# A change to a kernel

A Trainium2 kernel in raw Bass. Each change is traced through the code before it is run; then its result is given, and at the end why.

## The inputs

From the reference program:

~~~python
kernel_name = 'mk_conv_seq_d1_conv_nhwc192_r4_ff4c45'
~~~

The reference program's inputs, by name, type and shape:

~~~text
x: float32 [16, 56, 56, 48]
L0_conv_norm1_g: float32 [48]
L0_conv_norm1_b: float32 [48]
L0_conv_qkv_w: float32 [48, 144]
L0_conv_qkv_b: float32 [144]
L0_conv_rpb_table: float32 [169, 6]
L0_conv_proj_w: float32 [48, 48]
L0_conv_proj_b: float32 [48]
L0_conv_norm2_g: float32 [48]
L0_conv_norm2_b: float32 [48]
L0_conv_fc1_w: float32 [48, 192]
L0_conv_fc1_b: float32 [192]
L0_conv_fc2_w: float32 [192, 48]
L0_conv_fc2_b: float32 [48]
~~~

## The kernel

This version passes the check below. Parts that the changes do not touch are left out, as marked.

~~~python
import numpy as np
import concourse.bass as bass
from concourse import mybir
from contextlib import ExitStack
B, H, W, C = 16, 56, 56, 48
WS, SS, NH = 7, 3, 6
N = WS * WS
HD = C // NH
HID = 4 * C
# ... lines 10 to 15 stand in the diff
CH = 7
PT = TOK // CH
HALF = TOK // 2
PAIRS = UW // 2
G, HP = 2, 3
# ... lines 21 to 31 stand in the diff
SB = SQ * SQ
SM = 4096.0
SV = 64.0
SO = 256.0
LOGP = 8 * float(np.log(2.0))
WQ = 0
WK = FULL
WV = 2 * FULL
WF1 = WV + C
WF1B = WF1 + FULL
WP = WF1B + 2 * FULL
WCOLS = WP + C
HTOK = 4 * PT
GW = HTOK + FULL - PT
TLAG = 3
PLAG = 5
def exists(u):
    return not isinstance(u, int) or 0 <= u < UNITS
def done(u):
    return min(max(u + 1, 0), UNITS) if isinstance(u, int) else u + 1
def wait(engine, semaphore, value):
    if not (isinstance(value, int) and value <= 0):
        engine.wait_ge(semaphore, value)
def t_pair(t, slot):
    return (t - 1, slot - TLAG) if slot >= TLAG else (t - 2, slot - TLAG + PAIRS)
def v_pair(t, slot):
    return (t - 1, slot - PLAG) if slot >= PLAG else (t - 2, slot - PLAG + PAIRS)
def lin_at(t, k):
    if not isinstance(t, int):
# ... lines 61 to 67 stand in the diff
    with ctx:
        def sb(name, shape, dt, within=ctx):
            return within.enter_context(nc.sbuf_tensor(name, shape, dt))
        def sem(name):
            return ctx.enter_context(nc.semaphore(name))
# ... lines 73 to 82 left out
        xtok = sb("xtok", [PT, CH, FULL], f16)
        wh = sb("wh", [HL, WCOLS], f16)
        wl = sb("wl", [HL, WCOLS], f16)
        w2h = sb("w2h", [128, 3, C], f16)
        w2l = sb("w2l", [128, 3, C], f16)
        b2t = sb("b2t", [PT, C], f32)
        idt = sb("idt", [FULL, FULL], f16)
        banks = [ctx.enter_context(nc.psum_tensor(f"bank{i}", [128, 512], f32)) for i in range(7)]
        psT = ctx.enter_context(nc.psum_tensor("psT", [128, 1024], f16))
        lin, sc, st, po = banks[0], banks[1:3], banks[3:5], banks[5:7]
        s_x = [sem(f"x_loaded{i}") for i in range(2)]
        s_const = sem("constants_loaded")
        s_prep = sem("weights_prepared")
# ... lines 96 to 107 left out
        s_xtp = sem("x_transposed")
        s_xT = sem("xT_ready")
        s_lin = sem("lin_full")
        s_linfree = sem("lin_free")
        s_high = sem("qk_high_ready")
# ... lines 113 to 119 stand in the diff
        s_mtp = sem("m_transposed")
        s_mT = sem("mT_ready")
        s_mrow = sem("m_rows_written")
        s_st = sem("tscores_full")
# ... lines 124 to 131 left out
        s_OT = sem("OT_ready")
        s_pads = sem("mlp_pads_ready")
        s_h = sem("hidden_full")
        s_g = sem("gelu_ready")
        s_gl = sem("gelu_low_ready")
        s_x1b = sem("x1_with_bias")
# ... lines 138 to 144 stand in the diff
            nc.vector.tensor_reduce(ssum[:, :], x_of(u), AX.X, ALU.add).then_inc(s_sum, 1)
        def ln_mean(dve, n):
            dve.wait_ge(s_sum, n)
            nc.vector.tensor_scalar(nmean[:, :], ssum[:, :], -1.0 / C, None, ALU.mult).then_inc(s_mean, 1)
        def ln_centre(pool, u, par, n):
            wait(pool, s_xn, n - 2)
            pool.wait_ge(s_mean, n)
            nc.gpsimd.tensor_tensor(xc[par][:, :, :], x_of(u), nmean[:, :].unsqueeze(2).to_broadcast([PT, CH, C]),
                                    ALU.add).then_inc(s_xc, 1)
        def ln_square(act, par, n):
            wait(act, s_sqsum, n - 1)
            act.wait_ge(s_xc, n)
            nc.scalar.activation(sq[:, :, :], xc[par][:, :, :], ACT.Square).then_inc(s_sq, 1)
        def ln_sum_squares(dve, n):
            dve.wait_ge(s_sq, n)
            wait(dve, s_var, n - 1)
            nc.vector.tensor_reduce(sqsum[:, :], sq[:, :, :], AX.X, ALU.add).then_inc(s_sqsum, 1)
        def ln_variance(dve, n):
            dve.wait_ge(s_sqsum, n)
            nc.vector.tensor_scalar(var[:, :], sqsum[:, :], 1.0 / C, EPS, ALU.mult, ALU.add).then_inc(s_var, 1)
        def ln_rsqrt(pool, n):
            wait(pool, s_xn, n - 1)
            pool.wait_ge(s_var, n)
            nc.gpsimd.tensor_tensor(rstd[:, :], var[:, :], mhalf[:, :], ALU.pow).then_inc(s_pow, 1)
        def ln_scale(pool, par, n):
            wait(pool, s_xlo, n - 1)
            pool.wait_ge(s_pow, n + 1)
            nc.gpsimd.tensor_tensor(xn[:, :, :], xc[par][:, :, :], rstd[:, :].unsqueeze(2).to_broadcast([PT, CH, C]),
                                    ALU.mult).then_inc(s_xn, 1)
        def ln_high(act, n):
            act.wait_ge(s_xn, n)
            wait(act, s_xtp, n - 1)
            nc.scalar.activation(xtok[:, :, 0:C], xn[:, :, :], ACT.Copy, scale=SX).then_inc(s_xhi, 1)
        def ln_low(dve, n):
            dve.wait_ge(s_xhi, n)
            nc.vector.scalar_tensor_tensor(xtok[:, :, C:2 * C], xn[:, :, :], SX, xtok[:, :, 0:C],
                                           ALU.mult, ALU.subtract).then_inc(s_xlo, 1)
        def x_transposes(pe, n):
            pe.wait_ge(s_xlo, n)
            for c in range(CH):
                i = nc.tensor.transpose(psT[:, c * PT:(c + 1) * PT], xtok[:, c, :], idt[0:PT, 0:PT])
            i.then_inc(s_xtp, 1)
        actx = ExitStack()
        ctx.enter_context(actx)
        def sba(name, shape, dt):
            return sb(name, shape, dt, actx)
        w32 = sba("w32", [HL, WCOLS], f32)
# ... lines 192 to 218 stand in the diff
        rsum = sba("rsum", [AP_, 2, 4 * HP * 2 * G], f32)
        on = sba("on", [AP_, PAIRS, C], f32)
        otok = sba("otok", [AP_, PAIRS, FULL], f16)
        OT = sba("OT", [HL, TOK + FULL - PT], f16)
        def v_src(w, g):
            return lin[w * GP:w * GP + N, 0:PAIRS * C].rearrange("p (a g d) -> p a g d", g=G, d=HD)[:, :, g, :]
        def v_dst(V, par, w, g):
            return V[par][g * GP:g * GP + N, w, :, :, g * CP:g * CP + HD].rearrange("p a h d -> p (a h) d")
# ... lines 227 to 245 left out
        @block.sync
        def _(sp):
            def load(u, par):
                wait(sp, s_x[par], 8 * (u - par))
# ... lines 250 to 271 stand in the diff
            nc.gpsimd.memset(mhalf[:, :], -0.5).then_inc(s_pow, 1)
            pool.wait_ge(s_pow, 1)
            def step(t, par, late):
                def low(u, p):
                    pool.wait_ge(s_exp, PAIRS * u + p + 1)
                    nc.gpsimd.tensor_tensor(pl[p % 4][:, :, :, 0:N].rearrange("p a w n -> p w a n"), p32[p % 4][:, :, :, :],
                                            ph[p % 4][:, :, :, 0:N].rearrange("p a w n -> p w a n"),
                                            ALU.subtract).then_inc(s_pl, 1)
                for s in range(PAIRS):
# ... lines 281 to 283 left out
                    if exists(t + 2):
                        if s == 1:
                            ln_centre(pool, t + 2, par, t + 3)
                        if s == 3:
# ... lines 288 to 307 stand in the diff
        @block.scalar
# ... lines 309 to 319 stand in the diff
                    for w in range(2):
                        for g in range(G):
                            i = nc.scalar.activation(v_dst(Vh, par, w, g), v_src(w, g), ACT.Copy, scale=SV / (SX * SWT))
                    i.then_inc(s_vhigh, 1)
                def exp(u, p):
                    act.wait_ge(s_st, PAIRS * u + p + 1)
                    wait(act, s_pv, PAIRS * u + p - 3)
                    src = st[p % 2][0:AP_, 0:2 * COLS].rearrange("p (w a n) -> p w a n", w=2, n=N)
                    nc.scalar.activation(ph[p % 4][:, :, :, 0:N].rearrange("p a w n -> p w a n"), src, ACT.Exp,
                                         scale=1.0 / SB)
                    nc.scalar.activation(p32[p % 4][:, :, :, :], src, ACT.Exp, scale=1.0 / SB).then_inc(s_exp, 1)
                for s in range(PAIRS):
# ... lines 332 to 335 left out
                    if exists(t) and s == 6:
                        v_high()
                    u, p = t_pair(t, s)
                    if exists(u):
# ... lines 340 to 361 stand in the diff
            attention_phase(act, step, prepare)
        @block.tensor
        def _(pe):
            pe.wait_ge(s_const, NCONST)
            nc.tensor.matmul(banks[0][0:HL, 0:WF1], shift[:, 0, :], w32[0:C, 0:WF1], start=True, stop=True).then_inc(s_prep_p, 1)
            nc.tensor.matmul(banks[1][0:HL, 0:WP - WF1], shift[:, 1, :], w32[0:C, WF1:WP], start=True, stop=True)\
              .then_inc(s_prep_p, 1)
            def step(t, par, late):
                def lin_free(k):
                    wait(pe, s_linfree, lin_at(t, k))
                def qk_piece(j):
                    col = (WK, WQ)[j // 2]
# ... lines 374 to 390 stand in the diff
                        src = table[:, kind:kind + 2, :]
                    else:
                        src = table[:, kind:kind + 1, :].to_broadcast([AP_, 2, COLS])
                    nc.tensor.matmul(bank[:, 0:2 * COLS].rearrange("p (w n) -> p w n", w=2), idt[0:AP_, :], src,
                                     start=start, stop=False, skip_group_check=True)
# ... lines 396 to 422 stand in the diff
                    if p == 0:
                        pe.wait_ge(s_linfree, lin_at(t, 0))
                    if p % 4 == 0:
                        wait(pe, s_norm, 2 * (u - 1) + p // 4 + 1)
                    for hp in range(HP):
                        at = (p % 4 * HP + hp) * 2 * G * CP
                        dst = po[p // 4][:, at:at + 2 * G * CP].rearrange("p (w n) -> p w n", w=2)
                        for k, (pr, v) in enumerate(((ph, Vh), (ph, Vl), (pl, Vh))):
                            i = nc.tensor.matmul(dst, pr[p % 4][:, hp, :, :].rearrange("p w n -> p (w n)"),
                                                 v[upar][:, :, p, hp, :], start=(k == 0), stop=(k == 2))
                    i.then_inc(s_pv, 1)
                for s in range(PAIRS):
# ... lines 435 to 437 left out
                    if s + 1 < PAIRS and exists(t):
                        scores(t, par, s + 1)
                    if s + 1 == PAIRS and exists(t + 1):
                        scores(t + 1, 1 - par, 0)
# ... lines 442 to 448 stand in the diff
                        for k in range(PAIRS):
                            i = nc.tensor.transpose(psT[:, k * FULL:k * FULL + AP_], otok[:, k, :], idt[0:AP_, 0:AP_])
                        i.then_inc(s_otp, 1)
                    u, p = v_pair(t, s)
# ... lines 453 to 456 left out
                    if exists(t - 3) and s == 4:
                        pe.wait_ge(s_OT, done(t - 3))
                        lin_free(4)
                        for c in range(CH):
                            tok = OT[:, c * PT:c * PT + FULL]
                            dst = lin[:, c * C:(c + 1) * C]
                            nc.tensor.matmul(dst, tok, wh[:, WP:WP + C], start=True, stop=False)
                            i = nc.tensor.matmul(dst, tok, wl[:, WP:WP + C], start=False, stop=True)
# ... lines 465 to 467 left out
                    if exists(t + 2) and s == 7:
                        wait(pe, s_mT, done(t - 1))
                        wait(pe, s_OT, done(t - 3))
                        x_transposes(pe, t + 3)
            def prepare():
                pe.wait_ge(s_prep, 1)
            attention_phase(pe, step, prepare)
        @block.vector
        def _(dve):
            chain = [0]
            def link(i):
                chain[0] += 1
# ... lines 480 to 488 stand in the diff
            nc.vector.memset(otok[:, :, HL:FULL], 0.0)
            nc.vector.memset(on[:, :, :], 0.0)
            nc.vector.memset(OT[:, TOK:TOK + FULL - PT], 0.0)
            for k in (*ph, *pl):
                nc.vector.memset(k[:, :, :, N:GP], 1.0)
            nc.vector.memset(m16[:, :], 0.0)
            flat = "p w n -> p (w n)"
# ... lines 496 to 511 stand in the diff
                    for w in range(2):
                        for g in range(G):
# ... lines 514 to 527 stand in the diff
                    sums = po[b][0:AP_, 0:4 * HP * 2 * G * CP].rearrange("p (a d) -> p a d", d=CP)[:, :, HD]
                    nc.vector.reciprocal(rsum[:, b, :], sums).then_inc(s_rsum, 1)
                def normalize(b):
                    dve.wait_ge(s_rsum, 2 * (t - 2) + b + 1)
                    for w in range(2):
                        r = slice(w * GP, w * GP + N)
                        o = po[b][r, 0:4 * HP * 2 * G * CP].rearrange("p (a w g d) -> p a w g d", w=2, g=G, d=CP)[:, :, w, :, :]
                        dst = on[r, 4 * b:4 * b + 4, :].rearrange("p a (h g d) -> p (a h) g d", g=G, d=HD)
                        rs = rsum[r, b, :].rearrange("p (a w g) -> p a w g", w=2, g=G)[:, :, w, :]
                        i = nc.vector.tensor_tensor(dst, o[:, :, :, 0:HD], rs.unsqueeze(3).to_broadcast([N, 4 * HP, G, HD]),
                                                    ALU.mult)
                    i.then_inc(s_norm, 1)
                for s in range(PAIRS):
# ... lines 541 to 551 left out
                    if exists(t + 2) and s == 3:
                        ln_variance(dve, t + 3)
                    if exists(t + 1):
                        if s == 1 or s == 2:
# ... lines 556 to 575 stand in the diff
                        dve.wait_ge(s_lin, lin_at(t, 4) + 1)
# ... lines 577 to 599 stand in the diff
                        nc.vector.tensor_tensor(otok[:, :, C:2 * C], on[:, :, :], otok[:, :, 0:C],
                                                ALU.subtract).then_inc(s_olo, 1)
            def prepare():
                dve.wait_ge(s_const, NCONST)
                dve.wait_ge(s_prep_p, 2)
                row = w32[2 * C:HL, :]
                link(nc.vector.tensor_tensor(row[:, 0:WF1], row[:, 0:WF1], banks[0][2 * C:HL, 0:WF1], ALU.add))
                link(nc.vector.tensor_tensor(row[:, WF1:WP], row[:, WF1:WP], banks[1][2 * C:HL, 0:WP - WF1], ALU.add))
                link(nc.vector.tensor_scalar(w32[0:2 * C, 0:WF1], w32[0:2 * C, 0:WF1], gain[:, 0:1], None, ALU.mult))
                link(nc.vector.tensor_scalar(w32[0:2 * C, WF1:WP], w32[0:2 * C, WF1:WP], gain[:, 1:2], None, ALU.mult))
                link(nc.vector.tensor_scalar(w32[:, WQ:WQ + FULL], w32[:, WQ:WQ + FULL], float(HD ** -0.5), None, ALU.mult))
                link(nc.vector.tensor_scalar(wh[:, :], w32[:, :], SWT, None, ALU.mult))
                link(nc.vector.scalar_tensor_tensor(wl[:, :], w32[:, :], SWT, wh[:, :], ALU.mult, ALU.subtract))
                link(nc.vector.tensor_scalar(w2h[:, :, :], w2f[:, :, :], SWT, None, ALU.mult))
                f = "p a n -> p (a n)"
                link(nc.vector.scalar_tensor_tensor(w2l[:, :, :].rearrange(f), w2f[:, :, :].rearrange(f), SWT,
                                                    w2h[:, :, :].rearrange(f), ALU.mult, ALU.subtract))
# ... lines 617 to 627 stand in the diff
        gel = sb("gel", [128, 3, HTOK], f32)
        gh = [sb(f"gh{i}", [128, 3, GW], f16) for i in range(2)]
        gl = [sb(f"gl{i}", [128, 3, GW], f16) for i in range(2)]
        ybuf = [sb(f"ybuf{i}", [PT, CH * C], f32) for i in range(2)]
# ... lines 632 to 641 left out
        def _(sp):
            def step(t, par):
                if exists(t - 1):
                    sp.wait_ge(s_yo, done(t - 1))
                    sp.dma_start(out[bass.ds(t - 1, 1), :, :].rearrange("u p n -> p (u n)"),
                                 ybuf[1 - par][:, :]).then_inc(s_store[1 - par], 16)
            mlp_phase(sp, step)
            for par in range(2):
                sp.wait_ge(s_store[par], 16 * UNITS // 2)
        @block.gpsimd
        def _(pool):
            def step(t, par):
# ... lines 654 to 659 left out
                if exists(t + 4):
                    nc.gpsimd.tensor_tensor(x_of(t + 4), x_of(t + 4), b2t[:, :].unsqueeze(1).to_broadcast([PT, CH, C]),
                                            ALU.add).then_inc(s_x1b, 1)
            mlp_phase(pool, step)
        @block.scalar
        def _(act):
            def step(t, par):
                def gelu(k):
                    act.wait_ge(s_h, 3 * t + k + 1)
                    wait(act, s_gl, 3 * (t - 1) + k + 1)
                    hb = banks[3 * par + k]
                    cols = HTOK if k == 0 else 3 * PT
                    if k == 0:
                        wait(act, s_y, t - 1)
                    for dst in (gh[par], gel):
                        i = nc.scalar.activation(dst[:, k, 0:cols], hb[:, 0:cols], ACT.Gelu, scale=1.0 / (SX * SWT))
                        if k == 2:
                            i = nc.scalar.activation(dst[0:64, k, cols:HTOK], hb[0:64, cols:HTOK], ACT.Gelu,
                                                     scale=1.0 / (SX * SWT))
# ... lines 679 to 686 left out
                if exists(t + 1):
                    act.wait_ge(s_xtp, n - 3)
                    nc.scalar.activation(hT[1 - par][:, :], psT[0:HL, 0:TOK], ACT.Copy).then_inc(s_xT, 1)
# ... lines 690 to 697 left out
        def _(pe):
            def step(t, par):
                if exists(t):
                    pe.wait_ge(s_xT, t + 1 + UNITS)
                    wait(pe, s_g, 3 * (t - 1))
                    for k in range(2):
                        lo, hi = (0, HTOK) if k == 0 else (HTOK, TOK)
                        dst = banks[3 * par + k][:, 0:hi - lo]
                        nc.tensor.matmul(dst, wh[:, WF1:WF1 + FULL], hT[par][:, lo:hi], start=True, stop=False)
                        nc.tensor.matmul(dst, wl[:, WF1:WF1 + FULL], hT[par][:, lo:hi], start=False, stop=True).then_inc(s_h, 1)
                    for k in range(2):
                        lo, hi = (0, HTOK) if k == 0 else (HTOK, TOK)
# ... lines 710 to 714 left out
                if exists(t - 1):
                    pe.wait_ge(s_gl, 3 * t)
                    wait(pe, s_yo, t - 1)
                    for c in range(CH):
                        k, at = c // 4, (c % 4) * PT
                        dst = banks[6][:, c * C:(c + 1) * C]
# ... lines 721 to 730 left out
        def _(dve):
# ... lines 732 to 735 left out
            def step(t, par):
                def split(k):
                    dve.wait_ge(s_g, 3 * t + k + 1)
                    cols = 3 * PT if k == 1 else HTOK
                    nc.vector.tensor_tensor(gl[par][:, k, 0:cols], gel[:, k, 0:cols], gh[par][:, k, 0:cols],
                                            ALU.subtract).then_inc(s_gl, 1)
# ... lines 742 to 758 left out
                if exists(t - 1):
                    dve.wait_ge(s_y, done(t - 1))
                    dve.wait_ge(s_x1b, done(t - 1))
                    wait(dve, s_store[1 - par], 8 * (t - 1 - (1 - par)))
                    nc.vector.scalar_tensor_tensor(ybuf[1 - par][:, :].rearrange("p (c n) -> p c n", n=C),
                                                   banks[6][0:PT, 0:CH * C].rearrange("p (c n) -> p c n", n=C),
                                                   1.0 / SWT, x_of(t - 1), ALU.mult, ALU.add).then_inc(s_yo, 1)
            mlp_phase(dve, step)
def _windows(x):
    x = np.roll(x, (-SS, -SS), axis=(1, 2)).reshape(B, H // WS, WS, NWX, WS, C)
    x = x.transpose(1, 0, 3, 2, 4, 5).reshape(UNITS, CH, PT, C)
    return np.ascontiguousarray(x.transpose(0, 2, 1, 3)).reshape(UNITS, PT, CH * C)
def _image(y):
    y = y.reshape(UNITS, PT, CH, C).transpose(0, 2, 1, 3).reshape(H // WS, B, NWX, WS, WS, C)
    y = y.transpose(1, 0, 3, 2, 4, 5).reshape(B, H, W, C)
    return np.ascontiguousarray(np.roll(y, (SS, SS), axis=(1, 2)))
def _weights(qkv_w, qkv_b, proj_w, proj_b, fc1_w, fc1_b):
    def stack(w, b):
        return np.concatenate([w, w, b[None]], axis=0)
# ... lines 778 to 787 stand in the diff
    w[:, WF1:WF1 + 128] = fc1[:, 0:128]
    w[:, WF1B:WF1B + 64] = fc1[:, 128:HID]
    w[:, WF1B + FULL + 64:WF1B + 2 * FULL] = fc1[:, 128:HID]
    w[:, WP:WP + C] = stack(proj_w, proj_b)
    return w
def _position_bias(table):
# ... lines 794 to 808 stand in the diff
        col = (i % WS >= WS - SS) if kind % 2 else np.zeros(N, bool)
        region = 2 * row + col
# ... lines 811 to 817 stand in the diff
    p = {k.replace("L0_conv_", ""): np.asarray(v) for k, v in inputs.items()}
    shifts = np.zeros((C, 2, HL), np.float32)
# ... lines 820 to 840 stand in the diff
        "gains": gains,
        "shifts": shifts,
# ... lines 843 to 853 stand in the diff
            for k, a in arrays.items()]
    out = nc.dram_tensor("out_y", (UNITS, PT, CH * C), mybir.dt.float32, kind="ExternalOutput").ap()
    swin_block_kernel(nc, *args, out)
    r = run_bass_kernel_spmd(nc, [{f"in_{k}": a for k, a in arrays.items()}], core_ids=[0])
    return _image(r.results[0]["out_y"])
~~~

## The check

Each version is built for the chip and then run in the instruction-level simulator with its race detector on. The run must end, and the outputs must be finite and agree with the reference within bounds. A version can fail by a data race, a semaphore race, a deadlock, NaN or inf, wrong values, a read of memory that it has not written, or a refusal by the build. The simulator fills memory that was never written with NaN and refuses most reads of bytes that still belong to an earlier tile.

## Change 1, to the kernel above

~~~diff
--- before.py
+++ after.py
@@ -10,6 +10,8 @@
 NWX = W // WS
 EPS = 1e-5
 UW = 16
+QW = 4
+QUADS = UW // QW
 UNITS = B * (H // WS) * NWX // UW
 EDGE = UNITS - UNITS // (H // WS)
 TOK = UW * N
@@ -21,11 +23,12 @@
 GP = 64
 AP_ = GP + N
 FULL = 128
-KQ = 32
-KD = HP * HD
-MROW = KQ + KD
+HEADS = HP * G
+ROWS = 2 * HD * HEADS
+MROW = ROWS
 HL = 2 * C + 1
 COLS = HP * N
+QN = QW * N
 CP = HD + 1
 SX, SWT = 4096.0, 64.0
 SQ = 16.0
@@ -61,7 +64,7 @@
         return 6 * t + 1 + k
     return (4 * done(t) + (min(k, 4) if exists(t + 1) else 0) + done(t - 4) + (1 if k > 4 and exists(t - 3) else 0)
             + done(t - 1) + (1 if k > 5 and exists(t) else 0))
-def swin_block_kernel(nc, x, weights, gains, shifts, w2, b2, rpb, headrow_d, grow_d, maskt, ident, onescol, out):
+def swin_block_kernel(nc, x, weights, gains, shifts, w2, b2, rpb, lorow_d, maskt, ident, out):
     f32, f16 = mybir.dt.float32, mybir.dt.float16
     ALU, ACT, AX = mybir.AluOpType, mybir.ActivationFunctionType, mybir.AxisListType
     ctx = ExitStack()
@@ -113,7 +116,7 @@
         s_vhigh = sem("v_high_ready")
         s_sb = sem("score_operands_ready")
         s_tb = sem("tscore_operands_ready")
-        s_qbh = sem("q_low_blocks_ready")
+        s_vz = sem("v_blocks_cleared")
         s_s = sem("scores_full")
         s_max = sem("rowmax_ready")
         s_m16 = sem("m16_ready")
@@ -138,7 +141,7 @@
         s_y = sem("y_full")
         s_yo = sem("y_ready")
         s_store = [sem(f"stored{i}") for i in range(2)]
-        NCONST = 16 * 14
+        NCONST = 16 * 9
         def x_of(u):
             return xres[:, bass.ds(u, 1), :].rearrange("p u (c n) -> p (u c) n", n=C)
         def ln_sum(dve, u):
@@ -192,27 +195,25 @@
         gain = sba("gain", [2 * C, 2], f32)
         shift = sba("shift", [C, 2, HL], f32)
         w2f = sba("w2f", [128, 3, C], f32)
-        rpb32 = sba("rpb32", [AP_, 2, COLS], f32)
-        mask32 = sba("mask32", [AP_, 4, COLS], f32)
+        rpb32 = sba("rpb32", [FULL, 2, COLS], f32)
+        mask32 = sba("mask32", [FULL, 4, COLS], f32)
         bs_h = sba("bs_h", [AP_, 4, COLS], f16)
         bt_h = sba("bt_h", [AP_, 4, COLS], f16)
         bt_l = sba("bt_l", [AP_, 4, COLS], f16)
-        headrow = sba("headrow", [FULL, HP], f32)
-        grow = sba("grow", [FULL, G], f32)
-        xT = [sba(f"xT{i}", [HL, UW, GP], f16) for i in range(2)]
-        QA = [sba(f"QA{i}", [FULL, UW, N], f16) for i in range(2)]
-        KA = [sba(f"KA{i}", [FULL, UW, N], f16) for i in range(2)]
-        QB = [sba(f"QB{i}", [FULL, UW, N], f16) for i in range(2)]
-        QAg = [sba(f"QAg{i}", [FULL, UW, G, GP], f16) for i in range(2)]
-        KAh = [sba(f"KAh{i}", [FULL, HP, UW, N], f16) for i in range(2)]
-        KAg = [sba(f"KAg{i}", [FULL, UW, G, GP], f16) for i in range(2)]
-        QAh = [sba(f"QAh{i}", [FULL, HP, UW, N], f16) for i in range(2)]
-        QBh = [sba(f"QBh{i}", [FULL, HP, UW, N], f16) for i in range(2)]
+        lorow = sba("lorow", [FULL, 1], f32)
+        xT = [sba(f"xT{i}", [HL, QUADS, GP, QW], f16) for i in range(2)]
+        QAB = [sba(f"QAB{i}", [FULL, 2, QUADS, QN], f16) for i in range(2)]
+        KA = [sba(f"KA{i}", [FULL, QUADS, QN], f16) for i in range(2)]
+        KM = sba("KM", [FULL, QUADS, QN], f16)
+        QAg = [sba(f"QAg{i}", [FULL, QUADS, G, GP, QW], f16) for i in range(2)]
+        KAh = [sba(f"KAh{i}", [FULL, HP, QUADS, QN], f16) for i in range(2)]
+        KAg = [sba(f"KAg{i}", [FULL, QUADS, G, GP, QW], f16) for i in range(2)]
+        Qh = [sba(f"Qh{i}", [FULL, 2, HP, QUADS, QN], f16) for i in range(2)]
         Vh = [sba(f"Vh{i}", [AP_, 2, PAIRS, HP, G * CP], f16) for i in range(2)]
         Vl = [sba(f"Vl{i}", [AP_, 2, PAIRS, HP, G * CP], f16) for i in range(2)]
-        rowmax = sba("rowmax", [AP_, UW, HP], f32)
+        rowmax = sba("rowmax", [AP_, QW, HP, QUADS], f32)
         m16 = sba("m16", [AP_, FULL], f16)
-        mT = sba("mT", [HP * UW, AP_], f16)
+        mT = sba("mT", [HP * QUADS, G * QN], f16)
         p32 = [sba(f"p32_{i}", [AP_, 2, HP, N], f32) for i in range(4)]
         ph = [sba(f"ph{i}", [AP_, HP, 2, GP], f16) for i in range(4)]
         pl = [sba(f"pl{i}", [AP_, HP, 2, GP], f16) for i in range(4)]
@@ -250,22 +251,38 @@
                 sp.dma_start(xres[:, bass.ds(u, 1), :], x[bass.ds(u, 1), :, :].rearrange("u p n -> p u n")).then_inc(s_x[par], 16)
             for u in range(2):
                 load(u, u % 2)
-            for dst, src in ((w32, weights), (gain, gains), (shift, shifts), (w2f, w2), (b2t, b2), (rpb32, rpb),
-                             (mask32, maskt), (idt, ident), (headrow, headrow_d), (grow, grow_d), (Vh[0], onescol[0]),
-                             (Vh[1], onescol[0]), (Vl[0], onescol[1]), (Vl[1], onescol[1])):
+            for dst, src in ((w32, weights), (gain, gains), (shift, shifts), (idt, ident), (lorow, lorow_d), (rpb32, rpb),
+                             (mask32, maskt), (w2f, w2), (b2t, b2)):
                 sp.dma_start(dst[:], src).then_inc(s_const, 16)
             load(2, 0)
             def step(t, par, late):
+                new = 1 - par
                 if exists(t + 5) and not late:
                     load(t + 5, 1 - par)
                 if isinstance(t, int) and t == EDGE + 1:
                     load(t + 6, par)
                 if exists(t - 1):
                     sp.wait_ge(s_mT, done(t - 1))
-                    sp.wait_ge(s_qbh, done(t - 1))
                     for g in range(G):
-                        sp.dma_start(QBh[1 - par][MROW + g:MROW + g + 1, :, :, :].rearrange("o a w n -> o (a w) n"),
-                                     mT[:, g * GP:g * GP + N]).then_inc(s_mrow, 16)
+                        sp.dma_start(Qh[new][MROW + g:MROW + g + 1, 1, :, :, :].rearrange("o a q n -> o (a q) n"),
+                                     mT[:, g * QN:(g + 1) * QN]).then_inc(s_mrow, 16)
+                if exists(t + 1):
+                    sp.wait_ge(s_linfree, lin_at(t, 1) + 1)
+                    for hp in range(HP):
+                        sp.dma_start(KAh[new][hp:ROWS:HP, hp, :, :], KA[new][hp:ROWS:HP, :, :]).then_inc(s_sb, 16)
+                    sp.wait_ge(s_high, 4 * done(t + 1))
+                    for g in range(G):
+                        sp.dma_start(QAg[new][g:ROWS:G, :, g, 0:N, :].rearrange("p q n w -> p q (n w)"),
+                                     QAB[new][g:ROWS:G, 0, :, :]).then_inc(s_sb, 16)
+                if exists(t):
+                    wait(sp, s_st, PAIRS * done(t - 2))
+                    if not exists(t + 1):
+                        sp.wait_ge(s_linfree, lin_at(t - 1, 3) + 1)
+                    for hp in range(HP):
+                        sp.dma_start(Qh[par][hp:ROWS:HP, :, hp, :, :], QAB[par][hp:ROWS:HP, :, :, :]).then_inc(s_tb, 16)
+                    for g in range(G):
+                        sp.dma_start(KAg[par][g:MROW + G:G, :, g, 0:N, :].rearrange("p q n w -> p q (n w)"),
+                                     KA[par][g:MROW + G:G, :, :]).then_inc(s_tb, 16)
             attention_phase(sp, step, None)
         @block.gpsimd
         def _(pool):
@@ -288,20 +305,6 @@
                             ln_rsqrt(pool, t + 3)
                         if s == 4:
                             ln_scale(pool, par, t + 3)
-                    if exists(t) and s >= 5:
-                        hp = s - 5
-                        dst, src = QBh[par][:, hp, :, :], QB[par]
-                        lo = 0
-                        if hp == 0:
-                            pool.wait_ge(s_linfree, lin_at(t, 0))
-                            nc.gpsimd.tensor_tensor(dst[:, 0, :], src[:, 0, :], headrow[:, 0:1].to_broadcast([FULL, N]),
-                                                    ALU.mult)
-                            lo = 1
-                        i = nc.gpsimd.tensor_scalar(dst[:, lo:UW, :].rearrange("p w n -> p (w n)"),
-                                                    src[:, lo:UW, :].rearrange("p w n -> p (w n)"),
-                                                    headrow[:, hp:hp + 1], 1.0, ALU.mult, ALU.mult)
-                        if hp == HP - 1:
-                            i.then_inc(s_qbh, 1)
             def prepare():
                 pool.wait_ge(s_prep, 1)
             attention_phase(pool, step, prepare)
@@ -309,11 +312,18 @@
         def _(act):
             def step(t, par, late):
                 def qk_high(j):
-                    dst = (KA, QA)[j // 2][1 - par][:, 8 * (j % 2):8 * (j % 2) + 8, :].rearrange("p w n -> p (w n)")
+                    new, piece = 1 - par, slice(2 * (j % 2), 2 * (j % 2) + 2)
+                    src = lin[:, 0:HALF].rearrange("p (q n) -> p q n", n=QN)
                     act.wait_ge(s_lin, lin_at(t, j) + 1)
-                    if j == 0:
-                        wait(act, s_tb, 4 * done(t - 1))
-                    nc.scalar.activation(dst, lin[:, 0:HALF], ACT.Copy, scale=SQ / (SX * SWT)).then_inc(s_high, 1)
+                    if j < 2:
+                        wait(act, s_linfree, lin_at(t - 1, j) + 1 if exists(t) else 0)
+                        nc.scalar.activation(KM[:, piece, :], src, ACT.Copy, scale=lorow[:, 0:1]).then_inc(s_high, 1)
+                    else:
+                        if j == 2:
+                            wait(act, s_tb, 16 * (HP + G) * done(t - 1))
+                            wait(act, s_sb, 16 * (HP + G) * done(t - 1))
+                        nc.scalar.activation(QAB[new][:, 0, piece, :], src, ACT.Copy,
+                                             scale=SQ / (SX * SWT)).then_inc(s_high, 1)
                 def v_high():
                     act.wait_ge(s_lin, lin_at(t, 5) + 1)
                     wait(act, s_pv, PAIRS * done(t - 2))
@@ -340,22 +350,21 @@
                         exp(u, p)
                     if exists(t - 3) and s == 1:
                         act.wait_ge(s_otp, done(t - 3))
-                        nc.scalar.activation(OT[:, 0:TOK].rearrange("p (w n) -> p w n", n=N),
-                                             psT[0:HL, :].rearrange("p (w n) -> p w n", n=GP)[:, :, 0:N],
-                                             ACT.Copy).then_inc(s_OT, 1)
+                        for k in range(2):
+                            i = nc.scalar.activation(OT[:, k * HALF:(k + 1) * HALF].rearrange("p (j w n) -> p j w n", w=QW, n=N),
+                                                     psT[0:HL, k * QW * FULL:(k + 1) * QW * FULL]
+                                                     .rearrange("p (w j n) -> p j w n", w=QW, n=GP)[:, :, :, 0:N],
+                                                     ACT.Copy)
+                        i.then_inc(s_OT, 1)
                     if exists(t + 2) and s == 2:
                         ln_square(act, par, t + 3)
-                    if exists(t) and s in (3, 4):
-                        if s == 3:
-                            wait(act, s_st, PAIRS * done(t - 2))
-                        nc.scalar.activation(QAh[par][:, s - 2, :, :], QA[par][:, :, :], ACT.Copy,
-                                             scale=headrow[:, s - 2:s - 1]).then_inc(s_tb, 1)
                     if exists(t - 2) and s == 6:
                         act.wait_ge(s_norm, 2 * done(t - 2))
                         nc.scalar.activation(otok[:, :, 0:C], on[:, :, :], ACT.Copy).then_inc(s_ohi, 1)
                     if exists(t + 2) and s == 7:
                         act.wait_ge(s_xtp, done(t + 2))
-                        nc.scalar.activation(xT[par][:, :, 0:N], psT[0:HL, 0:TOK].rearrange("p (w n) -> p w n", n=N),
+                        nc.scalar.activation(xT[par][:, :, 0:N, :].rearrange("p q n w -> p q w n"),
+                                             psT[0:HL, 0:TOK].rearrange("p (q w n) -> p q w n", w=QW, n=N),
                                              ACT.Copy).then_inc(s_xT, 1)
             def prepare():
                 act.wait_ge(s_prep, 1)
@@ -374,17 +383,20 @@
                     if j == 0:
                         pe.wait_ge(s_xT, done(t + 1))
                     lin_free(j)
-                    tok = xT[1 - par][:, 8 * (j % 2):8 * (j % 2) + 8, 0:N]
+                    tok = xT[1 - par][:, 2 * (j % 2):2 * (j % 2) + 2, 0:N, :].rearrange("p q n w -> p q (n w)")
                     nc.tensor.matmul(lin[:, 0:HALF], wh[:, col:col + FULL], tok, start=True, stop=False)
                     nc.tensor.matmul(lin[:, 0:HALF], wl[:, col:col + FULL], tok, start=False, stop=True).then_inc(s_lin, 1)
                 def v_piece():
                     lin_free(5)
                     for p in range(PAIRS):
-                        tok = xT[par][:, 2 * p:2 * p + 2, :].rearrange("p w n -> p (w n)")
+                        first = 2 * (p // QW)
+                        tok = xT[par][:, first:first + 2, :, p % QW].rearrange("p q n -> p (q n)")
                         dst = lin[:, p * C:(p + 1) * C]
                         nc.tensor.matmul(dst, tok, wh[:, WV:WV + C], start=True, stop=False)
                         i = nc.tensor.matmul(dst, tok, wl[:, WV:WV + C], start=False, stop=True)
                     i.then_inc(s_lin, 1)
+                def of_window(blocks, p, w):
+                    return blocks[:, :, 2 * (p // QW) + w, :].rearrange("p a (n w) -> p a n w", w=QW)[:, :, :, p % QW]
                 def bias_pair(bank, table, in_last_strip, p, start):
                     kind = 2 * in_last_strip
                     if p % 4 == 3:
@@ -396,27 +408,27 @@
                 def scores(u, upar, p):
                     bank = sc[p % 2]
                     if p == 0:
-                        pe.wait_ge(s_sb, done(u))
+                        pe.wait_ge(s_sb, 16 * (HP + G) * done(u))
                     wait(pe, s_max, PAIRS * u + p - 1)
                     bias_pair(bank, bs_h, wrapped(u, late), p, True)
                     for w in range(2):
                         i = nc.tensor.matmul(bank[:, w * COLS:(w + 1) * COLS],
-                                             QAg[upar][:, 2 * p + w, :, :].rearrange("p g n -> p (g n)"),
-                                             KAh[upar][:, :, 2 * p + w, :], start=False, stop=True, skip_group_check=True)
+                                             QAg[upar][:, 2 * (p // QW) + w, :, :, p % QW].rearrange("p g n -> p (g n)"),
+                                             of_window(KAh[upar], p, w), start=False, stop=True, skip_group_check=True)
                     i.then_inc(s_s, 1)
                 def t_scores(u, upar, p):
                     bank = st[p % 2]
                     if p == 0:
-                        pe.wait_ge(s_tb, 4 * done(u))
+                        pe.wait_ge(s_tb, 16 * (HP + G) * done(u))
                         pe.wait_ge(s_mrow, 16 * G * done(u))
                     wait(pe, s_exp, PAIRS * u + p - 1)
                     bias_pair(bank, bt_h, wrapped(u, late), p, True)
                     bias_pair(bank, bt_l, wrapped(u, late), p, False)
                     for w in range(2):
-                        for q in (QAh, QBh):
+                        for level in range(2):
                             i = nc.tensor.matmul(bank[:, w * COLS:(w + 1) * COLS],
-                                                 KAg[upar][:, 2 * p + w, :, :].rearrange("p g n -> p (g n)"),
-                                                 q[upar][:, :, 2 * p + w, :], start=False, stop=True, skip_group_check=True)
+                                                 KAg[upar][:, 2 * (p // QW) + w, :, :, p % QW].rearrange("p g n -> p (g n)"),
+                                                 of_window(Qh[upar][:, level], p, w), start=False, stop=True, skip_group_check=True)
                     i.then_inc(s_st, 1)
                 def pv(u, upar, p):
                     pe.wait_ge(s_pl, PAIRS * u + p + 1)
@@ -442,7 +454,10 @@
                     if exists(t - 1) and s == 0:
                         pe.wait_ge(s_m16, done(t - 1))
                         pe.wait_ge(s_xT, done(t + 1))
-                        nc.tensor.transpose(psT[:, 0:AP_], m16[:, :], idt[0:AP_, 0:AP_]).then_inc(s_mtp, 1)
+                        for w in range(QW):
+                            i = nc.tensor.transpose(psT[0:HP * QUADS, w * FULL:w * FULL + AP_],
+                                                    m16[:, w * HP * QUADS:(w + 1) * HP * QUADS], idt[0:AP_, 0:AP_])
+                        i.then_inc(s_mtp, 1)
                     if exists(t - 3) and s == 1:
                         pe.wait_ge(s_olo, done(t - 3))
                         pe.wait_ge(s_mT, done(t - 1))
@@ -480,9 +495,20 @@
                 i.then_inc(s_link, 1)
                 dve.wait_ge(s_link, chain[0])
             for k in (*QAg, *KAg):
+                nc.vector.memset(k[:, :, :, :, :], 0.0)
+            for k in KAh:
                 nc.vector.memset(k[:, :, :, :], 0.0)
+            for k in Qh:
+                nc.vector.memset(k[:, :, :, :, :], 0.0)
+            for k in (*Vh, *Vl):
+                i = nc.vector.memset(k[:, :, :, :, :], 0.0)
+            i.then_inc(s_vz, 1)
+            dve.wait_ge(s_vz, 1)
+            for k in Vh:
+                for g in range(G):
+                    nc.vector.memset(k[g * GP:g * GP + N, :, :, :, g * CP + HD], SV / SO)
             for k in xT:
-                nc.vector.memset(k[:, :, :], 0.0)
+                nc.vector.memset(k[:, :, :, :], 0.0)
             nc.vector.memset(xtok[:, :, 2 * C:HL], SX)
             nc.vector.memset(xtok[:, :, HL:FULL], 0.0)
             nc.vector.memset(otok[:, :, 2 * C:HL], SO)
@@ -496,16 +522,20 @@
             def step(t, par, late):
                 new = 1 - par
                 def k_low(j):
+                    piece = slice(2 * j, 2 * j + 2)
                     dve.wait_ge(s_high, 4 * done(t) + j + 1)
-                    part = KA[new][GP:FULL, 8 * j:8 * j + 8, :].rearrange(flat)
-                    nc.vector.scalar_tensor_tensor(part, lin[GP:FULL, 0:HALF], SQ / (SX * SWT), part,
-                                                   ALU.mult, ALU.subtract).then_inc(s_linfree, 1)
+                    if j == 0:
+                        wait(dve, s_tb, 16 * (HP + G) * done(t - 1))
+                        wait(dve, s_sb, 16 * (HP + G) * done(t - 1))
+                    nc.vector.scalar_tensor_tensor(KA[new][:, piece, :], lin[:, 0:HALF].rearrange("p (q n) -> p q n", n=QN),
+                                                   SQ / (SX * SWT), KM[:, piece, :], ALU.mult,
+                                                   ALU.subtract).then_inc(s_linfree, 1)
                 def q_low(j):
+                    piece = slice(2 * j, 2 * j + 2)
                     dve.wait_ge(s_high, 4 * done(t) + j + 3)
-                    if j == 0:
-                        wait(dve, s_qbh, done(t - 1))
-                    nc.vector.scalar_tensor_tensor(QB[new][:, 8 * j:8 * j + 8, :].rearrange(flat), lin[:, 0:HALF],
-                                                   SQ / (SX * SWT), QA[new][:, 8 * j:8 * j + 8, :].rearrange(flat),
+                    nc.vector.scalar_tensor_tensor(QAB[new][:, 1, piece, :],
+                                                   lin[:, 0:HALF].rearrange("p (q n) -> p q n", n=QN),
+                                                   SQ / (SX * SWT), QAB[new][:, 0, piece, :],
                                                    ALU.mult, ALU.subtract).then_inc(s_linfree, 1)
                 def v_low():
                     dve.wait_ge(s_vhigh, done(t))
@@ -514,14 +544,13 @@
                             i = nc.vector.scalar_tensor_tensor(v_dst(Vl, par, w, g), v_src(w, g), SV / (SX * SWT),
                                                                v_dst(Vh, par, w, g), ALU.mult, ALU.subtract)
                     i.then_inc(s_linfree, 1)
-                def blocks(dst, src, rows, k):
-                    return nc.vector.tensor_scalar(dst, src[:, :, :], rows[:, k:k + 1], None, ALU.mult)
                 def rmax(p):
                     dve.wait_ge(s_s, PAIRS * t + p + 1)
                     if p == 0:
                         wait(dve, s_m16, done(t - 1))
-                    nc.vector.tensor_reduce(rowmax[:, 2 * p:2 * p + 2, :],
-                                            sc[p % 2][0:AP_, 0:2 * COLS].rearrange("p (a n) -> p a n", n=N),
+                    pair = slice(2 * (p // QW), 2 * (p // QW) + 2)
+                    nc.vector.tensor_reduce(rowmax[:, p % QW, :, pair].rearrange("p a q -> p q a"),
+                                            sc[p % 2][0:AP_, 0:2 * COLS].rearrange("p (q a n) -> p q a n", q=2, n=N),
                                             AX.X, ALU.max).then_inc(s_max, 1)
                 def invert_sums(b):
                     dve.wait_ge(s_pv, PAIRS * (t - 2) + 4 * b + 4)
@@ -556,20 +585,12 @@
                             k_low(s - 1)
                         if s == 3 or s == 4:
                             q_low(s - 3)
-                        if s == 3:
-                            dve.wait_ge(s_linfree, lin_at(t, 1) + 1)
-                            for hp in (0, 1):
-                                blocks(KAh[new][:, hp, :, :], KA[new], headrow, hp)
-                        if s == 4:
-                            blocks(KAh[new][:, 2, :, :], KA[new], headrow, 2)
-                            dve.wait_ge(s_high, 4 * done(t + 1))
-                            for g in range(G):
-                                i = blocks(QAg[new][:, :, g, 0:N], QA[new], grow, g)
-                            i.then_inc(s_sb, 1)
                     if exists(t - 1) and s == 0:
                         dve.wait_ge(s_mtp, done(t - 1))
                         wait(dve, s_mrow, 16 * G * done(t - 2))
-                        nc.vector.tensor_copy(mT[:, :], psT[0:HP * UW, 0:AP_]).then_inc(s_mT, 1)
+                        nc.vector.tensor_copy(mT[:, :].rearrange("p (g n w) -> p w g n", n=N, w=QW),
+                                              psT[0:HP * QUADS, 0:QW * FULL]
+                                              .rearrange("p (w g n) -> p w g n", w=QW, n=GP)[:, :, :, 0:N]).then_inc(s_mT, 1)
                     if exists(t - 2) and s == 2:
                         normalize(0)
                     if exists(t - 3) and s == 5:
@@ -577,23 +598,16 @@
                         y = lin[0:PT, 0:CH * C].rearrange("p (c n) -> p c n", n=C)
                         nc.vector.scalar_tensor_tensor(x_of(t - 3), y, 1.0 / (SO * SWT), x_of(t - 3),
                                                        ALU.mult, ALU.add).then_inc(s_linfree, 1)
-                    if exists(t) and s == 5:
-                        wait(dve, s_st, PAIRS * done(t - 2))
-                        for g in range(G):
-                            i = blocks(KAg[par][:, :, g, 0:N], KA[par], grow, g)
-                        i.then_inc(s_tb, 1)
                     if exists(t - 2) and s == 6:
                         normalize(1)
-                    if exists(t) and s == 6:
-                        blocks(QAh[par][:, 0, :, :], QA[par], headrow, 0).then_inc(s_tb, 1)
                     if exists(t + 2) and s == 7:
                         ln_low(dve, t + 3)
                     if exists(t) and s == 7:
                         v_low()
                     if exists(t) and s == 7:
                         dve.wait_ge(s_max, PAIRS * done(t))
-                        nc.vector.tensor_scalar(m16[:, 0:HP * UW].rearrange("p (a w) -> p a w", a=HP),
-                                                rowmax[:, :, :].rearrange("p w a -> p a w"), -1.0 / SM, LOGP * SB / SM,
+                        nc.vector.tensor_scalar(m16[:, 0:HP * UW], rowmax[:, :, :, :].rearrange("p w a q -> p (w a q)"),
+                                                -1.0 / SM, LOGP * SB / SM,
                                                 ALU.mult, ALU.add).then_inc(s_m16, 1)
                     if exists(t - 2) and s == 7:
                         dve.wait_ge(s_ohi, done(t - 2))
@@ -617,11 +631,11 @@
                 for k, (hi, lo) in enumerate(((bs_h, None), (bt_h, bt_l))):
                     for a in range(4):
                         both = p32[a][:, 0, :, :].rearrange(f)
-                        link(nc.vector.tensor_tensor(both, mask32[:, a, :], rpb32[:, k, :], ALU.add))
+                        link(nc.vector.tensor_tensor(both, mask32[0:AP_, a, :], rpb32[0:AP_, k, :], ALU.add))
                         link(nc.vector.tensor_scalar(hi[:, a, :], both, SB, None, ALU.mult))
                         if lo is not None:
                             link(nc.vector.scalar_tensor_tensor(lo[:, a, :], both, SB, hi[:, a, :], ALU.mult, ALU.subtract))
-                nc.vector.memset(rowmax[:, :, :], 0.0).then_inc(s_prep, 1)
+                nc.vector.memset(rowmax[:, :, :, :], 0.0).then_inc(s_prep, 1)
             attention_phase(dve, step, prepare)
         actx.close()
         hT = [sb(f"hT{i}", [HL, TOK], f16) for i in range(2)]
@@ -778,10 +792,9 @@
     qkv = stack(qkv_w, qkv_b)
     w = np.zeros((HL, WCOLS), np.float32)
     for k, at in enumerate((WQ, WK)):
-        cols = qkv[:, k * C:(k + 1) * C].reshape(HL, HP, G, HD)
-        for quadrant in range(4):
-            c = at + quadrant * KQ
-            w[:, c:c + KD] = cols[:, :, quadrant % 2, :].reshape(HL, KD)
+        cols = qkv[:, k * C:(k + 1) * C].reshape(HL, HEADS, HD)[:, [2 * (j % HP) + j % G for j in range(HEADS)], :]
+        cols = cols.transpose(0, 2, 1).reshape(HL, HD * HEADS)
+        w[:, at:at + ROWS] = np.concatenate([cols, cols], axis=1)
     w[2 * C, WK + MROW:WK + MROW + G] = SM / SQ
     w[:, WV:WV + C] = qkv[:, 2 * C:3 * C]
     fc1 = stack(fc1_w, fc1_b)
@@ -794,15 +807,15 @@
     i = np.arange(N)
     r, c = i // WS, i % WS
     at = (r[:, None] - r[None, :] + WS - 1) * (2 * WS - 1) + (c[:, None] - c[None, :] + WS - 1)
-    out = np.zeros((AP_, 2, HP, N), np.float32)
+    out = np.zeros((FULL, 2, HP, N), np.float32)
     for g in range(G):
         for hp in range(HP):
             m = table[:, 2 * hp + g][at]
             out[g * GP:g * GP + N, 0, hp] = m
             out[g * GP:g * GP + N, 1, hp] = m.T
-    return out.reshape(AP_, 2, COLS)
+    return out.reshape(FULL, 2, COLS)
 def _window_mask():
-    out = np.zeros((AP_, 4, HP, N), np.float32)
+    out = np.zeros((FULL, 4, HP, N), np.float32)
     i = np.arange(N)
     for kind in range(4):
         row = (i // WS >= WS - SS) if kind // 2 else np.zeros(N, bool)
@@ -811,7 +824,7 @@
         m = np.where(region[:, None] != region[None, :], -100.0, 0.0)
         for g in range(G):
             out[g * GP:g * GP + N, kind] = m[:, None, :]
-    return out.reshape(AP_, 4, COLS)
+    return out.reshape(FULL, 4, COLS)
 def kernel(**inputs):
     import concourse.bacc as bacc
     from concourse.bass_utils import run_bass_kernel_spmd
@@ -820,21 +833,12 @@
     shifts[:, 0, 2 * C] = p["norm1_b"]
     shifts[:, 1, 2 * C] = p["norm2_b"]
     gains = np.stack([np.concatenate([p[k]] * 2) for k in ("norm1_g", "norm2_g")], axis=1)
-    headrow = np.zeros((FULL, HP), np.float32)
-    grow = np.zeros((FULL, G), np.float32)
-    for quadrant in range(4):
-        for hp in range(HP):
-            headrow[quadrant * KQ + hp * HD:quadrant * KQ + (hp + 1) * HD, hp] = 1.0
-        grow[quadrant * KQ:quadrant * KQ + KD, quadrant % 2] = 1.0
-    for g in range(G):
-        grow[MROW + g, g] = 1.0
+    lorow = np.zeros((FULL, 1), np.float32)
+    lorow[ROWS // 2:ROWS] = SQ / (SX * SWT)
     w2 = np.zeros((128, 3, C), np.float32)
     w2[:, 0] = p["fc2_w"][0:128]
     for k in range(2):
         w2[64 * k:64 * k + 64, 1 + k] = p["fc2_w"][128:HID]
-    onescol = np.zeros((2, AP_, 2, PAIRS, HP, G, CP), np.float16)
-    for g in range(G):
-        onescol[0, g * GP:g * GP + N, :, :, :, g, HD] = SV / SO
     arrays = {
         "x": _windows(p["x"]),
         "weights": _weights(p["qkv_w"], p["qkv_b"], p["proj_w"], p["proj_b"], p["fc1_w"], p["fc1_b"]),
@@ -843,11 +847,9 @@
         "w2": w2,
         "b2": np.ascontiguousarray(np.broadcast_to(p["fc2_b"], (PT, C))),
         "rpb": _position_bias(p["rpb_table"]),
-        "headrow": headrow,
-        "grow": grow,
+        "lorow": lorow,
         "maskt": _window_mask(),
         "ident": np.eye(128, dtype=np.float16),
-        "onescol": onescol.reshape(2, AP_, 2, PAIRS, HP, G * CP),
     }
     nc = bacc.Bacc("TRN2", target_bir_lowering=False, num_devices=1)
     args = [nc.dram_tensor(f"in_{k}", a.shape, mybir.dt.from_np(a.dtype), kind="ExternalInput").ap()
~~~

### Trace

**Step 1. The hunks in order.**
- Constants: QW=4, QUADS=4, HEADS=6, ROWS=MROW=96, QN=196.
- Signature: `headrow_d`, `grow_d` and `onescol` go; `lorow_d` comes.
- Semaphores: `s_qbh` goes, `s_vz` comes, NCONST becomes 16*9.
- Buffers: QAB, KA, KM, QAg, KAh, KAg, Qh, xT, rowmax and mT get a quad layout.
- sync: new const list, `mT` rows into `Qh`, and ten replication DMAs per unit on `s_sb` and `s_tb`.
- gpsimd: the `QBh` blocks go.
- scalar: `qk_high`, OT copy, xT copy; the `QAh` copies go.
- tensor: token slices, `of_window`, scores, t_scores, four m transposes.
- vector: memsets, `k_low`, `q_low`, `rmax`, mT copy, m16; `blocks` goes.
- Host: weight column order, 128-row tables, `lorow`.

**Step 2. Constants and space.** Is NCONST right? The list holds w32, gain, shift, idt, lorow, rpb32, mask32, w2f and b2t: nine DMAs, 144. QA, KA and QB took 9408 bytes; QAB, KA and KM take 6272+3136+1568=10976. mT grows from 226 to 784. The growth is about 2 KiB. The large visible buffers, with 86016 bytes for xres taken as 64 units of 336 floats, come to roughly 185 KiB, below 208.

**Step 3. Head rows.** Does every row fall in the right head block? Row d*6+j holds head 2*(j%3)+j%2. Since 48 is divisible by 2 and 3, row%3=hp and row%2=g in both halves. `hp:ROWS:HP` gives 32 rows, `g:ROWS:G` gives 48. In KA, `lorow` is 0 on rows 0..47, so `k_low` stores K rounded; on rows 48..95 it stores K minus KM, the low part. Rows 96 and 97 give SQ*SM/SQ=4096, and `g:MROW+G:G` carries 96+g into KAg. The products match high and low parts.

**Step 4. Window order.** Pair p, side w is window 4*(2*(p//4)+w)+p%4. For p=0: windows 0 and 4; p=3: 3 and 7; p=7: 11 and 15. The masked windows 7 and 15 still sit at p%4==3, w=1. `v_piece` merges q stride 256 with n stride 4 over 64, exactly. The OT copy reads (w j n) and writes (j w n), which restores 4*(2k+j)+w.

**Step 5. The maximum row.** `rowmax[:, p%QW, :, pair]` turned to (q,a) is 2x3, as the reduction gives. m16 column is w*12+a*4+q. Each transpose puts 12 rows at psT columns w*128..w*128+112, within 1 KiB of its bank. The PSUM page says an odd 2-byte transpose zeroes the following half-word: column 113, which 0:N of each 64 group does not read. mT becomes (g n w), row a*4+q, and the DMA fills (a q) of row 96+g. Sound.

**Step 6. Unwritten bytes.** Who writes the off-diagonal blocks? The vector memsets clear QAg, KAg, KAh, Qh, Vh, Vl and xT. The ones column is written after `dve.wait_ge(s_vz, 1)`, at start partitions 0 and 64, value 0.25 as before. SP's first replication waits on `s_linfree`, raised by vector work behind those memsets. Closed. Operands are at most a partition and three free dims, and DMA partition steps lie in dim 0.

**Step 7. KA, KM and QAB reuse.** In step t unit t+1 overwrites unit t-1's buffer. `k_low(0)` waits for `s_tb` and `s_sb` at 80*done(t-1), and `qk_high(2)` does the same for QAB. KM piece j is rewritten only after `lin_at(t - 1, j) + 1`, its last reader. KAh and QAg were read by scores(t-1,7), issued on PE before the qk pieces whose result SP waits for. Qh and KAg wait for `s_st` through unit t-2. No data overlap is found.

**Step 8. `s_sb` as a counter.** Can unit t+1's increments fill unit t's wait? PE passes 80*done(t) in scores(t,0) at the end of step t-1. Only later does it issue the K pieces that lead to `lin_at(t,1)+1`, on which SP issues the next five DMAs. Every earlier batch has been seen complete.

**Step 9. `s_tb` in a middle step.** At t=30, SP issues unit 30's five DMAs after `s_linfree` for K of unit 31. The vector's `k_low(0)` there waited for `s_tb` 80*30=2400, covering units 0..29. Thus batch 29 is complete before batch 30 goes out. This protection comes entirely through `exists(t + 1)`.

**Step 10. `s_tb` at the end.** UNITS is 64. At step 62 SP issues batch 62, bringing the total to 5040. At step 63 no unit 64 exists, so no `k_low`, no `qk_high` and no `s_high` wait run. SP meets:
- `s_mT` at 63, which depends on maxima and not on `s_tb`;
- `s_st` at 8*done(61)=496, the last t_scores of unit 61, which needed only batch 61;
- `s_linfree` at `lin_at(62, 3) + 1`, the q_low of unit 63 made in step 62, whose predecessors waited for 80*62=4960.

Does any of them imply 5040? None does. SP then issues batch 63 on the same semaphore.

PE reaches t_scores(62,0) at slot 3 of step 63 and waits `s_tb` at 80*done(62)=5040. That wait comes after the event SP used (t_scores(61,7), slot 2), so it does not precede batch 63. Early increments of batch 63 can stand in for missing ones of batch 62. The DMA page says completion is not FIFO per issuing engine and that two in-flight DMAs sharing a semaphore can let such a wait pass early. Sharing the SP queue therefore orders nothing.

**Step 11. Is it visible?** Batch 62 was issued about a step earlier, so in simulated time it has likely landed and values would be right. The ordering is still absent. The older load path keeps two `s_x` semaphores and waits `8 * (u - par)` before reusing one, although each unit has its own xres column. The new final-step branch has no counterpart of that wait.

**Step 12. Other waits.** `s_mrow` batch t-1 follows `s_mT`, behind the vector's wait for 32*done(t-2), so it is ordered. The removed `s_qbh` has no visible wait left. SP's new waits in step t depend on slots 0..4, and PE needs `s_sb` at slot 7, so no cycle appears.

**Step 13. Weighing.** Layouts, data ordering and space hold in the printed lines. The one fault is the last reuse of `s_tb`: the wait for 5040 can be met by increments of batch 63 while batch 62 is open. The forecast is a semaphore race; some doubt remains because the timing there is wide.

Verdict before the run: it fails with a semaphore race (chance of passing: 35 in 100).

### Result

The version failed with a semaphore race.

~~~text
SemaphoreRace: PE (I-4576) waits for semaphore $123 tscore_operands_ready >= 5040, which can be met by SP (I-348) (incremented it to 4976), SP (I-349) (incremented it to 4992), SP (I-350) (incremented it to 5008), SP (I-351) (incremented it to 5024), SP (I-352) (incremented it to 5040) and also by SP (I-351) (incremented it to 5024), SP (I-352) (incremented it to 5040), SP (I-358) (incremented it to 5056), SP (I-359) (incremented it to 5072), SP (I-360) (incremented it to 5088): on hardware the wait may pass after either.
~~~

## Trying a fix

Step 10 found this fault: PE's wait for `s_tb` at 5040 counts batch 62 (I-348 to I-352), but batch 63's I-358 to I-360 can replace I-348 to I-350. SP must see 5040 before batch 63; its final branch lacks that wait.

~~~diff
--- before.py
+++ after.py
@@ -279,4 +279,5 @@
                     if not exists(t + 1):
                         sp.wait_ge(s_linfree, lin_at(t - 1, 3) + 1)
+                        sp.wait_ge(s_tb, 16 * (HP + G) * done(t - 1))
                     for hp in range(HP):
                         sp.dma_start(Qh[par][hp:ROWS:HP, :, hp, :, :], QAB[par][hp:ROWS:HP, :, :, :]).then_inc(s_tb, 16)
~~~

At t=63 the new wait is 80*63=5040, so every batch 63 increment follows all those that PE's wait counts. Batch 62 was issued in step 62 and needs nothing further, so no cycle arises. Earlier steps keep the ordering through `k_low`, and `s_sb` and `s_mrow` have theirs. No space is added. The remaining risk is a second fault that the first report hid, perhaps in the later phase or in the values. Chance of passing: 87 in 100.

The patched version passed the check.

The run confirms that the missing order in the last step was the fault, and it shows no second one; the patched version was not run on a chip. The patch cures the fault: SP sees batch 62 complete before it issues batch 63. It gives up only the overlap of those two batches in step 63, and the DMA replication stays. The printed `s_sb` and `s_mrow` waits need no such line.

## Why change 1 failed

The deciding rule is the Trainium skill's, from its DMA page: in-flight DMAs sharing a semaphore can fill each other's count. Before the change ACT and DVE raised `s_tb` themselves, and their waits on `s_otp` and `s_ohi` kept units 62 and 63 in order. A chip could let PE read stale `Qh` or `KAg`; by step 11's estimate the gap is about a step, which would make it unlikely in a given run; it was not run on a chip.

The trace in hindsight. Step 10 decided it, and its counts hold on recounting; by `t_pair`, t_scores of unit 62 starts at slot 3 of step 63, though PE's call to it stands in left-out lines. Its sentence that sharing the SP queue "orders nothing" goes too far. Within one ring a later packet's write comes after an earlier packet's read. Nothing is ordered across the engines over which the batches are spread, so the wait can still pass early. Step 9's middle case also holds: 2400 covers batches 0 to 29.

Step 2's space sum rested on the shape of `xres` in left-out lines. Step 11's timing was an estimate. The result settles the doubt in step 13: the missing order alone is refused, however wide the gap. The patched version leaves the `s_sb` and `s_mrow` counters of steps 8 and 12 as they were.

To carry over. When DMA batches for successive units share a cumulative semaphore, find the wait that sees each batch complete before the next is issued, and repeat this for the last unit, where an `exists(t + 1)` guard can remove that wait.
